# A change to a kernel

A Trainium2 kernel in raw Bass. Each change is traced through the code before it is run; then its result is given, and at the end why.

## The inputs

From the reference program:

~~~python
kernel_name = 'mk_macaron_d1_jaxref_r4_8deaf8'
~~~

The reference program's inputs, by name, type and shape:

~~~text
L0_attn_h: float32 [2, 2048, 256]
L0_attn_down_w: float32 [64, 256]
L0_attn_up_w: float32 [256, 64]
L0_attn_conv_w: float32 [3, 64, 4]
L0_attn_conv_b: float32 [3, 64]
L0_attn_Wr_w: float32 [3, 64, 64]
L0_attn_Wr_b: float32 [3, 64]
L0_attn_Wi_w: float32 [3, 64, 64]
L0_attn_Wi_b: float32 [3, 64]
L0_attn_log_a: float32 [3, 64]
L0_attn_out_w: float32 [3, 64, 64]
L0_attn_norm_w: float32 [3, 64]
L0_ffn_Wr: float32 [256, 8]
L0_ffn_br: float32 [8]
L0_ffn_ln_g: float32 [256]
L0_ffn_ln_b: float32 [256]
L0_ffn_W1: float32 [8, 256, 1024]
L0_ffn_b1: float32 [8, 1024]
L0_ffn_W2: float32 [8, 1024, 256]
L0_ffn_b2: float32 [8, 256]
~~~

## The kernel

This version passes the check below. Parts that the changes do not touch are left out, as marked.

~~~python
from contextlib import ExitStack, nullcontext
import concourse.bass as bass
from concourse import mybir
ALU = mybir.AluOpType
ACT = mybir.ActivationFunctionType
F32 = mybir.dt.float32
BF16 = mybir.dt.bfloat16
I32 = mybir.dt.int32
AX = mybir.AxisListType
ds = bass.ds
P = 128
LN_EPS = 1e-5
RMS_EPS = 1e-6
LOG1P_TERMS = 8
SUB = 24
LN_POW = [984, 1272, 1657, 1969]
LN_WIDE = [1008, 1297, 1681, 1971]
LN_LOGITS = [4080, 5161, 6816, 8377]
LN_KEEP_LOGITS = [1032, 1276, 1705, 2114]
DOWN = [4081, 5162, 6817, 8378]
KEEP_DOWN = [1033, 1278, 1707, 2115]
LN_MOMENTS = [[984, 985], [1272, 1273], [1656, 1657], [1968, 1969]]
LN_TRANSPOSE = [[3984, 4032], [5112, 5136], [6624, 6672], [8232, 8256]]
LN_KEEP = [[984, 1008], [1273, 1275], [1657, 1704], [2042, 2112]]
UP = [[5664, 5736], [7392, 7680], [8736, 8856], [10368, 10440]]
ADD = [[1417, 1440], [1850, 1874], [2209, 2211], [2593, 2616]]
SPREAD = [[4082, 5163, 6818, 8424], [4608, 5810, 7682, 9168], [5160, 6528, 8233, 9840]]
RESCALE = [[1009, 1299, 1729, 2093], [1152, 1444, 1875, 2280], [1296, 1612, 2064, 2429]]
TAP = [[1034, 1321, 1752, 2117], [1176, 1465, 1924, 2282], [1277, 1656, 2043, 2472]]
CONVOLVE = [[1032, 1344, 1752, 2137], [1153, 1464, 1877, 2304], [1298, 1680, 2066, 2472]]
GATES = [[4224, 5496, 7104, 8641], [4776, 5976, 7684, 9312], [5208, 6819, 8376, 10008]]
TANH = [[1056, 1368, 1800, 2161], [1177, 1512, 1925, 2328], [1320, 1706, 2113, 2496]]
GATE_INPUT = [[1080, 1392, 1800, 2210], [1224, 1512, 1970, 2352], [1320, 1728, 2092, 2520]]
ROOT = [[1080, 1417, 1920, 2232], [1224, 1536, 1968, 2376], [1344, 1753, 2116, 2544]]
SCAN = [[1104, 1418, 1848, 2256], [1248, 1560, 2016, 2400], [1368, 1776, 2136, 2544]]
PROJECT = [[4512, 5760, 7440, 9072], [5088, 6336, 8160, 9672], [5568, 7200, 8640, 10296]]
SQUARES = [[1128, 1440, 1922, 2280], [1272, 1608, 2040, 2424], [1369, 1801, 2160, 2592]]
NORMS = [[4560, 5808, 7681, 9120], [5113, 6480, 8208, 9792], [5616, 7248, 8688, 10344]]
RMS_ROOT = [[1129, 1464, 1923, 2281], [1274, 1609, 2041, 2448], [1416, 1921, 2162, 2593]]
INVERSE = [[1128, 1442, 1873, 2259], [1274, 1610, 2042, 2427], [1416, 1849, 2208, 2592]]
R_POW = [[None, None, 0, 72], [1464, 1968, 2280, 2640]]
R_CHOOSE = [[None, None, 48, 97], [1488, 1972, 2328, 2688]]
R_EXP = [[None, None, 72, 120], [1513, 2016, 2329, 2736]]
R_RANKS = [[None, None, 264, 552], [6096, 8088, 9408, 10968]]
R_PLACE = [[None, None, 72, 120], [1536, 2040, 2376, 2736]]
R_COUNTS = [[None, None, 408, 648], [6264, 8209, 9600, 11040]]
R_KEEP_COUNTS = [[None, None, 96, 144], [1561, 2041, 2401, 2760]]
# ... lines 48 to 51 left out
R_TURN_LOGITS = [[None, None, None, 216], [5809, 7683, 9024, 10536]]
R_MOMENTS = [[[None, None], [None, None], [None, None], [1, 49]], [[1441, 1443], [1872, 1876], [2257, 2258], [2594,
    2617]]]
R_SCATTER = [[[None, None, None, None], [None, None, None, None], [73, 120, 168, 216], [264, 312, 360, 408]],
    [[1560, 1608, 1656, 1704], [2040, 2088, 2136, 2160], [2376, 2424, 2472, 2520], [2760, 2808, 2856, 2904]]]
TABLE_PARTS = [[[None, None, None, None, None, None], [168, 216, 217, 264, 265, None]], [[1584, 1608, 1609, 1611,
    1613, 1704], [2065, 2088, 2089, 2090, 2091, 2112], [2424, 2425, 2426, 2428, 2430, 2496], [2761, 2784, 2785,
    2786, 2787, None]]]
LAYER_COLUMNS = 0
EXP_LOG_A = 0
LOG_SIGMOID = 2
def macaron_block(nc, h, down_w, up_w, conv_w, conv_b, gate_r_w, gate_r_b, gate_i_w, gate_i_b, log_a, out_w, norm_w,
                  router_w, router_b, ln_g, ln_b, w1_in, b1_in, w2_in, b2_in, out):
    NB, L, D = h.shape
    NT = NB * L // P
    NC = 4
    HC = NC // 2
    TPC = L // NC // P
    CH = L // NC
    KD = D // P
    E = router_w.shape[1]
    F = w1_in.shape[2]
    FC = F // P
    NL, DO = conv_b.shape
    T = NB * L
    NTH = NT // 2
    TH = T // 2
    FFNS = 2
    REGION = T + P
    PART = E * (P - 1)
    FULL = -(-(TH - PART) // P)
    EARLY = ((FULL,), (4, 9, 8))
    UPTO = ((1, NC - 1), tuple(range(NC)))
    FIRST = [[sum(e[:s]) for s in range(len(e) + 1)] for e in EARLY]
    TAKEN = (P * FULL, T - T // NC - PART)
    LAST = [(T - t + PART) // P for t in TAKEN]
    FIXED = (NT, NT)
    SLOTS = [FIRST[p][-1] + LAST[p] for p in range(FFNS)]
    COUNT = [list(e) + [LAST[p]] for p, e in enumerate(EARLY)]
    WITH = (FULL + E, (TH + PART) // P, (T - T // NC + PART) // P)
    PLACE = [[i + sum(b <= i for b in FIRST[0][1:]) for i in range(SLOTS[0])]]
    PLACE.append([PLACE[0][-1] + 1 + i + sum(b <= i for b in FIRST[1]) for i in range(SLOTS[1])])
    ENTRIES = max(map(max, COUNT))
    TABLES = [(p, s) for p in range(FFNS) for s in range(len(COUNT[p]))]
    EAGER = 4
    LATER = E - EAGER
    W1S = 3
    WE = KD * F
    C_MEAN, C_RS, C_GATE, C_ID = D, D + 1, D + 2, D + 3
    RW = D + 4
    RING = 5
    NJ = NB * TPC
# ... lines 104 to 108 left out
    routed = [nc.dram_tensor(f"routed_rows{f}", [E * REGION, RW], F32, kind="Internal").ap() for f in range(FFNS)]
    x_mid = nc.dram_tensor("x_middle", [T, D], F32, kind="Internal").ap()
    with ExitStack() as ctx:
        def sb(name, shape, dt=F32):
            return ctx.enter_context(nc.sbuf_tensor(name, shape, dt))
        def sem(name):
            return ctx.enter_context(nc.semaphore(name))
        def sems(name, n):
            return [sem(f"{name}{i}") for i in range(n)]
        bank = [ctx.enter_context(nc.psum_tensor(f"bank{i}", [P, 512], F32)) for i in range(8)]
# ... lines 119 to 122 left out
        rows_bcj = rows[:, :].rearrange("p (b c j w) -> p b c j w", b=NB, c=NC, j=TPC)
        ident = sb("ident", [P, P])
        wr = sb("wr", [P, KD * E])
        WC = P // (NB * KD)
# ... lines 127 to 133 left out
        NV = E * FC + 2 * KD + 5 * NL
        vec = sb("vec", [P, NV])
        V_G, V_B = E * FC, E * FC + KD
        V_CB, V_RB, V_IB, V_LA, V_NW = (E * FC + 2 * KD + i * NL for i in range(5))
        U_CB, U_RB, U_IB, U_LS, U_NW, NU = 4, 5, 6, 7, 8, 9
# ... lines 139 to 158 left out
        LARGE = NC * E * ENTRIES
# ... lines 160 to 163 left out
        NS = TPC * NB
        rms_s = sb("rms_s", [P, HC * NS])
        rms_i = sb("rms_i", [P, HC * NS])
        RAW_D = 3 * NL * P
# ... lines 168 to 210 left out
        SEG = max(max(COUNT[0][0] * 3, COUNT[1][-1], 2 * max(EARLY[1])) * E, LATER * COUNT[0][0])
# ... lines 212 to 230 left out
        res = [[sb(f"res{i}_{s}", [P, D]) for s in range(2)] for i in range(2)]
        b_in = [bank[0][:, s * D:(s + 1) * D] for s in range(2)]
        b_hid = [bank[1], bank[2]]
        b_out = [bank[3][:, s * D:(s + 1) * D] for s in range(2)]
        bk = [[bank[4], bank[5]], [bank[6], bank[7]]]
        s_par = sem("params_loaded")
        s_rt = sem("router_weights_loaded")
# ... lines 238 to 246 left out
        s_tp = sem("param_transposed")
        s_tpe = sem("param_kept")
# ... lines 249 to 304 left out
        N_PAR = 24
        block = ctx.enter_context(nc.Block())
        def tile_of(c, b, j, lo, n):
            return rows[:, (b * NC * TPC + c * TPC + j) * RW + lo:(b * NC * TPC + c * TPC + j) * RW + lo + n]
        def column_of(c, col):
            return rows_bcj[:, :, c, :, col]
        def tables_at(p, s):
            return TABLES.index((p, s)) + 1
        def slots_used(eng, p):
            eng.wait_ge(s_tab, tables_at(p, len(COUNT[p]) - 1))
            return eng.value_load(tab_used[p][0:1, 0:1], min_val=FIXED[p], max_val=SLOTS[p])
        def routed_sem(p, c):
            return s_sc[p][c // HC] if p == 0 else s_sc[p][c]
        def turn(l, c):
            return c // HC * NL + l + 1
        def expert_of(eng, p, i):
            return eng.value_load(tab_b[p][0:1, i:i + 1], min_val=0, max_val=(E - 1) * FC)
        def has_tile(eng, used, p, i):
            return nullcontext() if i < FIXED[p] else eng.If(used > i)
        @block.sync
        def _(sp):
            def second_weights(e):
                sp.dma_start(w2[:, e * WE:(e + 1) * WE].rearrange("p (c d) -> p c d", c=FC),
                             w2_rows[e * F:(e + 1) * F, :].rearrange("(c p) d -> p c d", p=P)).then_inc(s_w, 16)
            def load_parameters():
                n_par = [0]
                def load(dst, src):
                    sp.dma_start(dst, src).then_inc(s_par, 16)
                    n_par[0] += 1
                    if n_par[0] % 6 == 0:
                        second_weights(n_par[0] // 6 - 1)
# ... lines 336 to 353 left out
            def load_x(stage, c, sequences=range(NB)):
                src = x_in if stage == 0 else x_mid
                for b in sequences:
                    t0 = (b * NC + c) * TPC
                    sp.dma_start(rows_t[:, t0:t0 + TPC, 0:D],
                                 src[t0 * P:(t0 + TPC) * P, :].rearrange("(j p) d -> p j d", p=P)
                                 ).then_inc(s_x[stage][c * NB + b], 16)
            def empty_rows(r):
                sp.dma_start(routed[r].rearrange("(e q) w -> q e w", e=E)[0:P, :, :],
                             fill[:, None, :].to_broadcast([P, E, RW])).then_inc(s_fill[r], 16)
            def second_weights_by_use(k):
                eb = sp.value_load(later[0:1, k:k + 1], min_val=EAGER * FC, max_val=(E - 1) * FC)
                sp.dma_start(w2[:, ds(eb * (WE // FC), WE)].rearrange("p (c d) -> p c d", c=FC),
                             w2_rows[ds(eb * (F // FC), F), :].rearrange("(c p) d -> p c d", p=P)).then_inc(s_wl[k], 16)
            def slot_rows(p, i):
                row = sp.value_load(tab_row[p][0:1, i:i + 1], min_val=0, max_val=E * REGION - P)
                if i >= RING:
                    sp.wait_ge(m_s[p][i % RING], i // RING * 16)
                sp.dma_start(pay[p][i % RING][:, :], routed[p][ds(row, P), :]).then_inc(m_pay[p][i % RING], 16)
            def slot_weights(p, i):
                eb = expert_of(sp, p, i)
                if i >= W1S:
                    sp.wait_ge(m_h[p], 2 * (i - W1S) + 2)
                sp.dma_start(w1[i % W1S][:, :].rearrange("p (k f) -> p k f", k=KD),
                             w1_rows[ds(eb * (D // FC), D), :].rearrange("(k p) f -> p k f", p=P)
                             ).then_inc(m_w[p][i % W1S], 16)
            def next_weights(p, i):
                if i in FIRST[p]:
                    sp.wait_ge(s_tab, tables_at(p, FIRST[p].index(i)))
                slot_weights(p, i)
            def next_rows(p, i):
                if i in FIRST[p]:
# ... lines 386 to 388 left out
                    sp.wait_ge(s_tab, tables_at(p, s))
                    for c in range(UPTO[p][s - 1] + 1 if s else 0, UPTO[p][s] + 1):
                        of_sem = NTH * 16 if p == 0 else NJ * 16
                        sp.wait_ge(routed_sem(p, c), of_sem)
                    if i:
# ... lines 394 to 399 left out
            def results_stored(p, used):
                for k in range(RING):
                    sp.wait_ge(m_s[p][k], 16 * len(range(k, used, RING)))
            def first_pass():
                n = SLOTS[0]
                for i in range(n):
                    if i + W1S == FIXED[0]:
                        used = slots_used(sp, 0)
                    if i + W1S < n:
                        with has_tile(sp, used if i + W1S >= FIXED[0] else None, 0, i + W1S):
                            next_weights(0, i + W1S)
                    if i + RING - 1 < n:
                        with has_tile(sp, used if i + W1S >= FIXED[0] else None, 0, i + RING - 3):
                            next_rows(0, i + RING - 1)
                    if i + 2 < LATER:
                        second_weights_by_use(i + 2)
                    if i == 3:
                        empty_rows(0)
                    if i == FIRST[0][1]:
                        empty_rows(1)
                    if i in WITH:
                        for j in range(i - RING, i):
                            with has_tile(sp, used if i + W1S >= FIXED[0] else None, 0, j):
                                sp.wait_ge(m_s[0][j % RING], j // RING * 16 + 16)
                        load_x(1, WITH.index(i))
            def between_passes():
                used = slots_used(sp, 0)
                for i in range(EARLY[1][0]):
                    next_rows(1, i)
                for u in range(FIXED[0], SLOTS[0] + 1):
                    with sp.If(used == u):
                        for i in range(W1S):
                            last = max(j for j in range(u) if j % W1S == i)
                            sp.wait_ge(m_h[0], 2 * last + 2)
                            next_weights(1, i)
                        results_stored(0, u)
                load_x(1, NC - 1)
            def last_pass():
                n = SLOTS[1]
                for i in range(FIXED[1] - W1S):
                    next_weights(1, i + W1S)
                    next_rows(1, i + RING - 1)
                used = slots_used(sp, 1)
                def tail(i):
                    with sp.If(used == i):
                        results_stored(1, i)
                    if i < n:
                        with sp.If(used > i):
                            next_weights(1, i)
                            if i + 2 < n:
                                next_rows(1, i + 2)
                            tail(i + 1)
                next_rows(1, FIXED[1] + 1)
                tail(FIXED[1])
# ... lines 454 to 477 left out
        def _(pool):
            g = nc.gpsimd
            g.memset(ident[:, :], 0.0)
            pool.drain()
            g.affine_select(out=ident[:, :], in_=ident[:, :], compare_op=ALU.not_equal, fill=1.0, base=0,
                            pattern=[[-1, P]], channel_multiplier=1).then_inc(s_c1, 1)
            g.memset(tri_f[:, :], 1.0)
# ... lines 485 to 511 left out
            def powers(m, c):
                pool.wait_ge(s_mv[m], c + 1)
                k = m > 0 and m == LN
                n = NJ if k else 2 * NJ
                g.tensor_tensor(inv_std[k][c % 2][:, 0:n], var_eps[k][c % 2][:, 0:n], minus_half[:, 0:n], ALU.pow
                                ).then_inc(s_pow[m], 1)
            def route(f, c, part):
                pool.wait_ge(s_ds[f], c + 1)
                for k in range(2 * part, 2 * part + 2):
                    t = (k // TPC * NC + c) * TPC + k % TPC
                    g.indirect_dma_start(
                        out=routed[f], out_offset=bass.IndirectOffsetOnAxis(ap=dest[:, t:t + 1], axis=0),
                        in_=rows[:, t * RW:(t + 1) * RW], in_offset=None,
                        bounds_check=E * REGION - 1, oob_is_err=False).then_inc(routed_sem(f, c), 16)
            last_token = pool.to_reg(T - 1)
            def store(p, i):
                pool.wait_ge(m_r[p], i + 1)
                g.indirect_dma_start(
                    out=x_out if p else x_mid,
                    out_offset=bass.IndirectOffsetOnAxis(ap=pay[p][i % RING][:, C_ID:C_ID + 1].bitcast(I32), axis=0),
                    in_=res[p][i % 2][:, :], in_offset=None, bounds_check=last_token, oob_is_err=False
                ).then_inc(m_s[p][i % RING], 16)
            def beside(at):
                for k in range(SUB * at, SUB * (at + 1)):
                    for c in range(NC):
                        if k == LN_POW[c]:
                            powers(LN, c)
                        for f, m in ((0, R1), (1, R2)):
                            if k == R_POW[f][c]:
                                powers(m, c)
                            for part in range(NJ // 2):
                                if k == R_SCATTER[f][c][part]:
                                    route(f, c, part)
            def half_through(p, i):
                pool.wait_ge(m_h[p], i * 2 + 1)
            def first_pass():
                n = SLOTS[0]
                for i in range(n + 2):
                    if i in FIRST[0][1:]:
                        beside(2 * (PLACE[0][i] - 1))
                    if i == FIXED[0]:
                        used = slots_used(pool, 0)
                    if i >= 2:
                        with has_tile(pool, used if i >= FIXED[0] else None, 0, i - 2):
                            store(0, i - 2)
                    if i < n:
                        beside(2 * PLACE[0][i])
                        with has_tile(pool, used if i >= FIXED[0] else None, 0, i):
                            half_through(0, i)
                        beside(2 * PLACE[0][i] + 1)
            def last_pass():
                n = SLOTS[1]
                for i in range(FIXED[1]):
                    if i in FIRST[1]:
                        beside(2 * (PLACE[1][i] - 1))
                    if i >= 2:
                        store(1, i - 2)
                    beside(2 * PLACE[1][i])
                    half_through(1, i)
                    beside(2 * PLACE[1][i] + 1)
                used = slots_used(pool, 1)
                def tail(i):
                    with pool.If(used == i):
                        store(1, i - 2)
                        store(1, i - 1)
                    if i < n:
                        with pool.If(used > i):
                            store(1, i - 2)
                            tail(i + 1)
                tail(FIXED[1])
# ... lines 582 to 591 left out
        def _(dve):
# ... lines 593 to 602 left out
            for n in range(NB * KD):
                last = v.tensor_copy(pick[n * WC:n * WC + E, n // KD * E:n // KD * E + E], ident[n * WC:n * WC + E, n * WC:n * WC + E])
            last.then_inc(s_c2, 1)
            dve.wait_ge(s_c1, 3)
            def moments(m, c, part):
                k = int(m == LN)
                mvs, ve = mv[k][c % 2], var_eps[k][c % 2]
                if m != R2:
                    dve.wait_ge(s_x[m][c * NB + part], 16)
                    tiles = [(part, j) for j in range(TPC)]
                else:
                    tiles = [(b, 2 * part + j) for j in range(2) for b in range(NB)]
                dve.drain()
# ... lines 616 to 629 left out
            def wide(c):
                dve.wait_ge(s_pow[LN], c + 1)
                if c >= HC:
                    dve.wait_ge(r_y[c % 2], turn(NL - 1, c - HC))
                    dve.drain()
                rs = inv_std[1][c % 2][:, 0:NJ].rearrange("p (b j) -> p j b", b=NB)
                v.tensor_copy(r_a_b[c % 2].rearrange("p (j b n) -> p j b n", b=NB, n=DO),
                              rs[:, :, :, None].to_broadcast([P, TPC, NB, DO])).then_inc(r_si[c % 2], 1)
            def centre_down():
                dve.wait_ge(s_par, 16 * N_PAR)
                raw = rec[0:DO, RAW_D:RAW_D + D]
                v.tensor_reduce(mean_d[0:DO, 0:1], raw, AX.X, ALU.add)
                dve.drain()
                v.scalar_tensor_tensor(out=raw, in0=mean_d[0:DO, 0:1].to_broadcast([DO, D]), scalar=-1.0 / D, in1=raw,
                                       op0=ALU.mult, op1=ALU.add).then_inc(s_dnc, 1)
            def centre_router():
                dve.wait_ge(s_rt, 16)
                dve.wait_ge(s_wrc, 1)
                v.scalar_tensor_tensor(out=wr_c[:, :].rearrange("p (k w) -> p k w", k=KD)[:, :, 0:E],
                                       in0=bank[3][:, None, 0:E].to_broadcast([P, KD, E]), scalar=-1.0 / D,
                                       in1=wr[:, :].rearrange("p (k e) -> p k e", k=KD), op0=ALU.mult, op1=ALU.add
                                       ).then_inc(s_wrk, 1)
            def jx(a):
                return a[:, :].rearrange("p (j e) -> p j e", e=E)
            def per_e(a):
                return a[:, None, :].to_broadcast([P, NJ, E])
            def per_j(a):
                return a[:, :, None].to_broadcast([P, NJ, E])
# ... lines 658 to 712 left out
            def keep_counts(f, c):
                dve.wait_ge(s_cnt[f], c + 1)
                v.tensor_copy(cnt_c[:, c, :], bk[c % 2][0][:, 2 * NJ * E:2 * NJ * E + E]).then_inc(s_kept[f], 1)
                dve.drain()
            def tables(f, s, part):
                n, upto = COUNT[f][s], UPTO[f][s]
                last = s + 1 == len(COUNT[f])
                c0 = 0 if f == 0 else upto
                classes = upto + 1 - c0
                kinds = classes + (1 if f and not last else 0)
                m = kinds * E
                i0 = FIRST[f][s]
                rw, tb, of = (t[f][:, i0:i0 + n] for t in (tab_row, tab_b, tab_off))
                large = m * n > SEG
                bs = (beyond_l if large else beyond_s)[:, 0:n * (m - 1)].rearrange("p (t e) -> p t e", e=m - 1)
                jp = (jump_l if large else jump_s)[:, 0:n * (m - 1)].rearrange("p (t e) -> p t e", e=m - 1)
                def by_kind(a):
                    return a[:, 0:m].rearrange("p (k e) -> p k e", e=E)
                def for_kinds(a):
                    return a[:, None, :].to_broadcast([P, kinds, E])
                if part == 0:
                    if s == 0:
                        v.memset(done[:, :], 0.0)
                        v.tensor_copy(row_done[:, :], e_base[:, :])
                        dve.drain()
                    left = (classes - 1 if not last else classes) * E
                    whole = slice(left, left + E)
                    if not last:
# ... lines 741 to 855 left out
            def layer_columns():
                dve.wait_ge(s_tpe, 1)
                v.tensor_copy(lay_l[:, :, U_CB], vec[:, V_CB:V_CB + NL])
                v.tensor_copy(lay_l[:, :, U_NW], vec[:, V_NW:V_NW + NL])
                v.tensor_scalar(lay_l[:, :, U_RB], vec[:, V_RB:V_RB + NL], 0.5, None, ALU.mult)
                v.tensor_scalar(lay_l[:, :, U_IB], vec[:, V_IB:V_IB + NL], 0.5, None, ALU.mult)
                v.scalar_tensor_tensor(out=a0, in0=la, scalar=-1.0, in1=la, op0=ALU.mult, op1=ALU.max).then_inc(s_absla, 1)
# ... lines 863 to 882 left out
            def unit(l, u):
                return lay[:, l * NU + u:l * NU + u + 1]
            def convolve(l, c):
                cc = c % 2
                seq = seq_b[cc]
                if c == 0:
                    v.memset(seq[:, 0:3], 0.0)
                else:
                    v.tensor_copy(seq[:, 0:3], past_cols[:, l * 3:l * 3 + 3])
                dve.wait_ge(r_c0[c % 2], turn(l, c))
# ... lines 893 to 900 left out
            def gate_input(l, c):
                cc = c % 2
                dve.wait_ge(r_t[c % 2], turn(l, c))
                v.scalar_tensor_tensor(out=r_ti_b[cc], in0=r_ti_b[cc], scalar=1.0, in1=r_x_b[cc], op0=ALU.add, op1=ALU.mult)
                dve.drain()
                dve.wait_ge(r_ti[c % 2], turn(l, c))
                v.tensor_scalar(r_x_b[cc], r_a_b[cc], 1.0, 0.0, ALU.subtract, ALU.min)
                dve.drain()
                v.scalar_tensor_tensor(out=r_x_b[cc], in0=r_a_b[cc], scalar=1.0, in1=r_x_b[cc], op0=ALU.add, op1=ALU.mult
                                       ).then_inc(r_q[c % 2], 1)
            def scan(l, c):
                cc = c % 2
                dve.wait_ge(r_gt[c % 2], turn(l, c))
                v.tensor_tensor(r_x_b[cc], r_x_b[cc], r_ti_b[cc], ALU.mult)
                dve.drain()
                prev = 0.0 if c == 0 else state[:, l:l + 1]
                v.tensor_tensor_scan(r_a_b[cc], r_a_b[cc], r_x_b[cc], prev, ALU.mult, ALU.add).then_inc(r_h[c % 2], 1)
                dve.drain()
                v.tensor_copy(state[:, l:l + 1], r_a_b[cc][:, CH - 1:CH])
            def inverse(l, c):
                cc = c % 2
                dve.wait_ge(r_sr[c % 2], turn(l, c))
                one = slice(cc * NS, (cc + 1) * NS)
                v.reciprocal(rms_i[:, one], rms_s[:, one])
                dve.drain()
                if l == NL - 1:
                    return
                v.tensor_copy(r_a_b[cc].rearrange("p (g n) -> p g n", n=DO), rms_i[:, one, None].to_broadcast([P, NS, DO])
                              ).then_inc(r_si[c % 2], 1)
            def rescale(l, c):
                cc = c % 2
                dve.wait_ge(r_rb[c % 2], turn(l, c))
                if l == 0:
                    dve.wait_ge(s_seq, c + 1)
                v.tensor_tensor(seq_b[cc][:, 3:3 + CH], r_ti_b[cc], bk[cc][0][:, :], ALU.mult).then_inc(r_xx[c % 2], 1)
            def add_recurrence(c, hh):
                cc = c % 2
                dve.wait_ge(s_up, c * 2 + hh + 1)
                for j in range(2):
                    for b in range(NB):
                        r = tile_of(c, b, 2 * hh + j, 0, D)
                        f = cc * NS + (2 * hh + j) * NB + b
                        last = v.scalar_tensor_tensor(out=r, in0=bk[cc][b][:, j * D:(j + 1) * D], scalar=rms_i[:, f:f + 1],
                                                      in1=r, op0=ALU.mult, op1=ALU.add)
                last.then_inc(s_add, 1)
# ... lines 946 to 984 left out
            def norm(p, i):
                dve.wait_ge(m_pay[p][i % RING], i // RING * 16 + 16)
                if i >= 2:
                    dve.wait_ge(m_xt[p], i - 1)
                a = pay[p][i % RING]
                v.tensor_scalar(mn[p][i % 2][:, :], a[:, 0:D], a[:, C_MEAN:C_MEAN + 1], a[:, C_RS:C_RS + 1],
                                ALU.subtract, ALU.mult).then_inc(m_xn[p], 1)
                token = a[:, C_ID:C_ID + 1].bitcast(I32)
                v.tensor_tensor(token, token, tab_off[p][:, i:i + 1], ALU.add)
            def activate(p, i):
                eb = expert_of(dve, p, i)
                dve.wait_ge(m_h[p], i * 2 + 2)
                for c in range(FC // 2, FC):
                    last = v.tensor_scalar(act_t[i % 2][:, c * P:(c + 1) * P], b_hid[1][:, c % 4 * P:(c % 4 + 1) * P],
                                           vec[:, ds(eb + c, 1)], 0.0, ALU.add, ALU.max)
                last.then_inc(m_a[p], 1)
# ... lines 1001 to 1013 left out
            def begin_stage(p, i):
                if i >= 2:
                    finish(p, i - 2)
                beside(2 * (PLACE[p][i] - 1))
                norm(p, i)
                norm(p, i + 1)
            def next_norm(p, i):
                if i < SLOTS[p] and i not in FIRST[p] and i - 1 not in FIRST[p]:
                    norm(p, i)
            def next_finish(p, i):
                if i >= 0 and i + 1 not in FIRST[p][1:]:
                    finish(p, i)
            def slot_in_front(p, i):
                if i in FIRST[p][1:]:
                    finish(p, i - 1)
                else:
                    next_finish(p, i - 2)
            def first_pass():
                n = SLOTS[0]
                for i in range(n + 2):
                    if i in FIRST[0][1:]:
                        begin_stage(0, i)
                    if i < FIXED[0]:
                        slot_in_front(0, i)
                        next_norm(0, i + 2)
                        beside(2 * PLACE[0][i])
                        activate(0, i)
                        beside(2 * PLACE[0][i] + 1)
                        continue
                    if i == FIXED[0]:
                        used = slots_used(dve, 0)
                    with has_tile(dve, used, 0, i - 2):
                        finish(0, i - 2)
                    if i < n:
                        if i + 2 < n:
                            with dve.If(used > i):
                                norm(0, i + 2)
                        beside(2 * PLACE[0][i])
                        with dve.If(used > i):
                            activate(0, i)
                        beside(2 * PLACE[0][i] + 1)
            def last_pass():
                n = SLOTS[1]
                for i in range(FIXED[1]):
                    if i in FIRST[1]:
                        begin_stage(1, i)
                    slot_in_front(1, i)
                    next_norm(1, i + 2)
                    beside(2 * PLACE[1][i])
                    activate(1, i)
                    beside(2 * PLACE[1][i] + 1)
                used = slots_used(dve, 1)
                def tail(i):
                    with dve.If(used == i):
                        finish(1, i - 2)
                        finish(1, i - 1)
                    if i < n:
                        with dve.If(used > i):
                            finish(1, i - 2)
                            next_norm(1, i + 2)
                            activate(1, i)
                            tail(i + 1)
                tail(FIXED[1])
# ... lines 1077 to 1100 left out
        def _(act):
            a = nc.scalar
            def parameters():
                act.wait_ge(s_tp, 1)
                a.activation(vec[:, :], bank[0][:, 0:NV], ACT.Copy).then_inc(s_tpe, 1)
                for m in range(3):
                    a.activation(rec_t[:, m * NL * P:(m + 1) * NL * P], bank[1 + m][:, 0:NL * P], ACT.Copy)
                a.activation(down_t[:, :], bank[0][:, P:P + KD * DO], ACT.Copy)
                a.activation(up_t[:, :], bank[0][:, 2 * P:2 * P + D], ACT.Copy)
                for b in range(NB):
                    last = a.activation(up_r[b * DO:(b + 1) * DO, b * E:(b + 1) * E],
                                        bank[1][b * DO:(b + 1) * DO, NL * P:NL * P + E], ACT.Copy)
                last.then_inc(s_tpe, 1)
            def exp_log_a():
                act.wait_ge(s_absla, 1)
                a.activation(logs[:, 8:8 + NL], logs[:, 0:NL], ACT.Exp, scale=-1.0).then_inc(s_expla, 1)
            def keep(m, c, part):
                for n in range(2 * part, 2 * part + 2):
                    act.wait_ge(s_tr[m], c * 4 + n + 1)
                    if n == 0 and (m, c) != (R1, 0):
                        if c == 0:
                            act.wait_ge(s_lg[R1], NC)
                        else:
                            act.wait_ge(s_lg[m], c)
                            if m == LN:
                                act.wait_ge(s_dn, c)
                    a.activation(xn_t[:, n // KD, n % KD, :], bk[c % 2][n % 2][:, :], ACT.Copy).then_inc(s_te[m], 1)
            def keep_logits(m, c):
                act.wait_ge(s_lg[m], c + 1)
                if c >= HC:
                    act.wait_ge(s_ls[m], c - 1)
                elif m == LN:
                    act.wait_ge(s_ls[R1], NC - HC + c + 1)
                a.activation(lg_t[c % 2][:, :], bk[c % 2][0][:, :], ACT.Copy).then_inc(s_lk[m], 1)
            def exponentials(f, c):
                act.wait_ge(s_ex[f], c + 1)
                a.activation(expo[c % 2][:, :], below[c % 2][:, :], ACT.Exp).then_inc(s_exd[f], 1)
            def keep_down(c):
                act.wait_ge(s_dn, c + 1)
                if c >= HC:
                    act.wait_ge(s_ls[1], c - 1)
                a.activation(r_ti_b[c % 2], bk[c % 2][1][:, :], ACT.Copy).then_inc(s_seq, 1)
            def unit(l, u):
                return lay[:, l * NU + u:l * NU + u + 1]
            def tap(l, c):
                act.wait_ge(r_xx[c % 2], turn(l, c))
                if (l, c) == (0, 0):
                    act.wait_ge(s_lsd, 1)
                a.activation(r_x_b[c % 2], seq_b[c % 2][:, 3:3 + CH], ACT.Identity, scale=unit(l, 3), bias=unit(l, U_CB)
                             ).then_inc(r_c0[c % 2], 1)
            def gates(l, c):
                cc = c % 2
                act.wait_ge(r_g[c % 2], turn(l, c))
                for b in range(NB):
                    o = NB - 1 - b
                    last = a.activation(r_ti_b[cc][b * DO:(b + 1) * DO, :], bk[cc][1][o * DO:(o + 1) * DO, :], ACT.Tanh,
                                        scale=0.5, bias=unit(l, U_IB)[o * DO:(o + 1) * DO, :])
                last.then_inc(r_t[c % 2], 1)
                a.activation(r_a_b[cc], bk[cc][0][:, :], ACT.Tanh, scale=0.5, bias=unit(l, U_RB))
                act.drain()
                a.activation(r_a_b[cc], r_a_b[cc], ACT.Exp, scale=unit(l, U_LS), bias=unit(l, U_LS)).then_inc(r_ti[c % 2], 1)
            def root(l, c):
                act.wait_ge(r_q[c % 2], turn(l, c))
                a.activation(r_x_b[c % 2], r_x_b[c % 2], ACT.Sqrt, scale=-0.25).then_inc(r_gt[c % 2], 1)
            def squares(l, c):
                cc = c % 2
                act.wait_ge(r_y[c % 2], turn(l, c))
                a.activation(r_x_b[cc], bk[cc][0][:, :], ACT.Square)
                a.activation(r_ti_b[cc], bk[cc][0][:, :], ACT.Copy, scale=unit(l, U_NW)).then_inc(r_yk[c % 2], 1)
            def rms_root(l, c):
                cc = c % 2
                act.wait_ge(r_ss[c % 2], turn(l, c))
                a.activation(rms_s[:, cc * NS:(cc + 1) * NS], bk[cc][1][:, 0:NS], ACT.Sqrt, scale=1.0 / DO,
                             bias=eps_rms[:, :]).then_inc(r_sr[c % 2], 1)
# ... lines 1175 to 1204 left out
            def affine(p, i):
                act.wait_ge(m_xt[p], i + 1)
                for k in range(KD):
                    last = a.activation(mn_t[p][i % 2][:, k * P:(k + 1) * P], b_in[i % 2][:, k * P:(k + 1) * P],
                                        ACT.Identity, scale=vec[:, V_G + k:V_G + k + 1], bias=vec[:, V_B + k:V_B + k + 1])
                last.then_inc(m_xk[p], 1)
            def activate(p, i):
                eb = expert_of(act, p, i)
                act.wait_ge(m_h[p], i * 2 + 1)
                if i >= 2:
                    act.wait_ge(m_y[p], i - 1)
                for c in range(FC // 2):
                    last = a.activation(act_t[i % 2][:, c * P:(c + 1) * P], b_hid[0][:, c * P:(c + 1) * P], ACT.Relu,
                                        bias=vec[:, ds(eb + c, 1)])
                last.then_inc(m_b[p], 1)
            def begin_stage(p, i):
                beside(2 * (PLACE[p][i] - 1))
                act.wait_ge(s_tab, tables_at(p, FIRST[p].index(i)))
                affine(p, i)
            def next_affine(p, i):
                if i < SLOTS[p] and i not in FIRST[p]:
                    affine(p, i)
            def first_pass():
                n = SLOTS[0]
                for i in range(n):
                    if i in FIRST[0][1:]:
                        begin_stage(0, i)
                    if i == FIXED[0]:
                        used = slots_used(act, 0)
                    if i < FIXED[0]:
                        next_affine(0, i + 1)
                        beside(2 * PLACE[0][i])
                        activate(0, i)
                    else:
                        with act.If(used > i):
                            next_affine(0, i + 1)
                            activate(0, i)
                    beside(2 * PLACE[0][i] + 1)
            def last_pass():
                n = SLOTS[1]
                for i in range(FIXED[1]):
                    if i in FIRST[1]:
                        begin_stage(1, i)
                    next_affine(1, i + 1)
                    beside(2 * PLACE[1][i])
                    activate(1, i)
                    beside(2 * PLACE[1][i] + 1)
                used = slots_used(act, 1)
                def tail(i):
                    if i < n:
                        with act.If(used > i):
                            next_affine(1, i + 1)
                            activate(1, i)
                            tail(i + 1)
                tail(FIXED[1])
# ... lines 1260 to 1276 left out
        def _(pe):
            t = nc.tensor
            def parameters():
                pe.wait_ge(s_par, 16 * N_PAR)
                for k in range(KD):
                    t.matmul(bank[1][:, NL * P:NL * P + E], rec[:, RAW_D + D + k * P:RAW_D + D + (k + 1) * P],
                             wr_c[:, k * WC:k * WC + E], start=k == 0, stop=k == KD - 1)
                t.transpose(bank[0][:, 0:NV], vec_rows, ident[0:NV, 0:NV])
                for m in range(3):
                    for l in range(NL):
                        o = (m * NL + l) * P
                        t.transpose(bank[1 + m][:, l * P:(l + 1) * P], rec[:, o:o + P], ident[:, :])
                pe.wait_ge(s_dnc, 1)
                for k in range(KD):
                    t.transpose(bank[0][:, P + k * DO:P + (k + 1) * DO], rec[0:DO, RAW_D + k * P:RAW_D + (k + 1) * P],
                                ident[0:DO, 0:DO])
                for k in range(KD):
                    last = t.transpose(bank[0][:, 2 * P + k * P:2 * P + (k + 1) * P],
                                       rec[:, RAW_D + D + k * P:RAW_D + D + (k + 1) * P], ident[:, :])
                last.then_inc(s_tp, 1)
            def transposes(m, c, part):
                cc = c % 2
                pe.wait_ge(s_x[m][c * NB + part], 16)
                if part == 0:
                    if c >= HC:
                        pe.wait_ge(s_kept[m], c - 1)
                    elif m == LN:
                        pe.wait_ge(s_kept[R1], NC - HC + c + 1)
                for n in range(2 * part, 2 * part + 2):
                    if n >= 2:
                        pe.wait_ge(s_te[m], c * 4 + n - 1)
                    b, k = n // KD, n % KD
                    for j in range(TPC):
                        last = t.transpose(bk[cc][n % 2][:, j * P:(j + 1) * P], tile_of(c, b, j, k * P, P), ident[:, :])
                    last.then_inc(s_tr[m], 1)
            def router_sums():
                pe.wait_ge(s_rt, 16)
                for k in range(KD):
                    last = t.matmul(bank[3][:, 0:E], ones_f, wr[:, k * E:(k + 1) * E], start=k == 0, stop=k == KD - 1)
                last.then_inc(s_wrc, 1)
            def logits(m, c):
                pe.wait_ge(s_te[m], c * 4 + 4)
                for b in range(NB):
                    for k in range(KD):
                        n = b * KD + k
                        last = t.matmul(bk[c % 2][0][n * WC:(n + 1) * WC, :], wr_c[:, k * WC:(k + 1) * WC], xn_t[:, b, k, :],
                                        start=True, stop=True)
                last.then_inc(s_lg[m], 1)
            def turn_logits(f, c):
                cc = c % 2
                pe.wait_ge(s_lk[f], c + 1)
                if f:
                    pe.wait_ge(s_add, c * 2 + 2)
                o = bk[cc][1][:, 0:NJ * E].rearrange("p (b j e) -> p b j e", b=NB, j=TPC)
                for j in range(TPC):
                    last = t.matmul(o[:, :, j, :], lg_t[cc][:, j * P:(j + 1) * P],
                                    pick[:, :].rearrange("p (b e) -> p b e", b=NB), start=True, stop=True)
                if f:
                    for j in range(TPC):
                        last = t.matmul(bk[cc][1][:, NJ * E + j * NB * E:NJ * E + (j + 1) * NB * E],
                                        r_ti_b[cc][:, j * P:(j + 1) * P], up_r[:, :], start=True, stop=True)
                last.then_inc(s_ls[f], 1)
            def ranks(f, c):
                pe.wait_ge(s_oh[f], c + 1)
                o3 = bk[c % 2][0][:, NJ * E:2 * NJ * E].rearrange("p (e j) -> p e j", e=E)
                t.matmul(o3, tri[:, :], onehot, start=True, stop=False)
                t.matmul(o3, ones[:, :], sums_t[:, :, 0:NJ], start=False, stop=True).then_inc(s_rk[f], 1)
            def counts(f, c):
                pe.wait_ge(s_seen[f], c + 1)
                o = bk[c % 2][0][:, 2 * NJ * E:2 * NJ * E + E]
                t.matmul(o.rearrange("p (e o) -> p e o", o=1), ones[:, :], seen, start=True, stop=True).then_inc(s_cnt[f], 1)
            def down(c):
                pe.wait_ge(s_te[LN], c * 4 + 4)
                for k in range(KD):
                    for b in range(NB):
                        last = t.matmul(bk[c % 2][1][b * DO:(b + 1) * DO, :], down_t[:, k * DO:(k + 1) * DO],
                                        xn_t[:, b, k, :], start=k == 0, stop=k == KD - 1)
                last.then_inc(s_dn, 1)
            def gates(l, c):
                pe.wait_ge(r_xc[c % 2], turn(l, c))
                for m, b in ((1, 0), (1, 1), (0, 0), (0, 1)):
                    o = (m * NL + l) * P + b * DO
                    to = (b + m) % NB
                    last = t.matmul(bk[c % 2][m][to * DO:(to + 1) * DO, :], rec_t[b * DO:(b + 1) * DO, o:o + DO],
                                    r_x_b[c % 2][b * DO:(b + 1) * DO, :], start=True, stop=True)
                last.then_inc(r_g[c % 2], 1)
            def project(l, c):
                pe.wait_ge(r_h[c % 2], turn(l, c))
                o = (2 * NL + l) * P
                t.matmul(bk[c % 2][0][:, :], rec_t[:, o:o + P], r_a_b[c % 2], start=True, stop=True).then_inc(r_y[c % 2], 1)
            def norms(l, c):
                pe.wait_ge(r_yk[c % 2], turn(l, c))
                for j in range(TPC):
                    last = t.matmul(bk[c % 2][1][:, j * NB:(j + 1) * NB], r_x_b[c % 2][:, j * P:(j + 1) * P], half_sel[:, :],
                                    start=True, stop=True)
                last.then_inc(r_ss[c % 2], 1)
            def spread(l, c):
                pe.wait_ge(r_si[c % 2], turn(l, c))
                if l == 0:
                    pe.wait_ge(s_lk[LN], c + 1)
                for j in range(TPC):
                    last = t.transpose(bk[c % 2][0][:, j * P:(j + 1) * P], r_a_b[c % 2][:, j * P:(j + 1) * P], ident[:, :])
                last.then_inc(r_rb[c % 2], 1)
            def up(c, hh):
                pe.wait_ge(r_sr[c % 2], turn(NL - 1, c))
                if hh:
                    pe.wait_ge(s_add, c * 2 + 1)
                for j in range(2):
                    jj = 2 * hh + j
                    for b in range(NB):
                        last = t.matmul(bk[c % 2][b][:, j * D:(j + 1) * D],
                                        r_ti_b[c % 2][b * DO:(b + 1) * DO, jj * P:(jj + 1) * P],
                                        up_t[b * DO:(b + 1) * DO, :], start=True, stop=True)
                last.then_inc(s_up, 1)
            def beside(at):
                for k in range(SUB * at, SUB * (at + 1)):
                    for c in range(NC):
                        for part in range(2):
                            if k == LN_TRANSPOSE[c][part]:
                                transposes(LN, c, part)
                            if k == UP[c][part]:
                                up(c, part)
                            if c == NC - 1 and k == R1_TRANSPOSE[part]:
                                transposes(R1, c, part)
                        if c == NC - 1 and k == R1_LOGITS:
                            logits(R1, c)
                        if k == LN_LOGITS[c]:
                            logits(LN, c)
                        if k == DOWN[c]:
                            down(c)
                        for l in range(NL):
                            if k == SPREAD[l][c]:
                                spread(l, c)
                            if k == GATES[l][c]:
                                gates(l, c)
                            if k == PROJECT[l][c]:
                                project(l, c)
                            if k == NORMS[l][c]:
                                norms(l, c)
                        for f in range(FFNS):
                            if k == R_TURN_LOGITS[f][c]:
                                turn_logits(f, c)
                            if k == R_RANKS[f][c]:
                                ranks(f, c)
                            if k == R_COUNTS[f][c]:
                                counts(f, c)
            def in_motion(n):
                for _ in range(n):
                    t.matmul(b_hid[1][:, 0:P], ident[:, :], ident[:, :], start=True, stop=True)
            def turn_input(p, i):
                pe.wait_ge(m_xn[p], i + 1)
                if i:
                    pe.wait_ge(m_xk[p], i)
                for k in range(KD):
                    last = t.transpose(b_in[i % 2][:, k * P:(k + 1) * P], mn[p][i % 2][:, k * P:(k + 1) * P], ident[:, :])
                last.then_inc(m_xt[p], 1)
            def first_product(p, i, q):
                half = q // 2
                if q == 0:
                    pe.wait_ge(m_xk[p], i + 1)
                    pe.wait_ge(m_w[p][i % W1S], i // W1S * 16 + 16)
                if q % 2 == 0 and i:
                    pe.wait_ge(m_a[p] if half else m_b[p], i)
                for c in range(q * 2, q * 2 + 2):
                    for k in range(KD):
                        last = t.matmul(b_hid[half][:, c % 4 * P:(c % 4 + 1) * P],
                                        w1[i % W1S][:, k * F + c * P:k * F + (c + 1) * P],
                                        mn_t[p][i % 2][:, k * P:(k + 1) * P], start=k == 0, stop=k == KD - 1)
                if q % 2:
                    last.then_inc(m_h[p], 1)
            def second_product(p, i, q, eb):
                if q == 0:
                    pe.wait_ge(m_b[p], i + 1)
                    pe.wait_ge(m_a[p], i + 1)
                    if i:
                        pe.wait_ge(m_yk[p], i)
                for c in range(q * 2, q * 2 + 2):
                    last = t.matmul(b_out[i % 2], act_t[i % 2][:, c * P:(c + 1) * P],
                                    w2[:, ds(eb * (WE // FC) + c * D, D)], start=c == 0, stop=c == FC - 1)
                if q == 3:
                    last.then_inc(m_y[p], 1)
            def second_expert(p, i):
                if p == 0 and i < LATER:
                    if i == 0:
                        pe.wait_ge(s_w, 16 * EAGER)
                    pe.wait_ge(s_wl[i], 16)
                return expert_of(pe, p, i)
            def second_products(p, i):
                eb = second_expert(p, i)
                for q in range(4):
                    second_product(p, i, q, eb)
            def begin_stage(p, i):
                beside(8 * (PLACE[p][i] - 1))
                if i == 0:
                    pe.wait_ge(s_tab, tables_at(p, 0))
                    turn_input(p, i)
                else:
                    eb = second_expert(p, i - 1)
                    for q in range(4):
                        if q == 2:
                            pe.wait_ge(s_tab, tables_at(p, FIRST[p].index(i)))
                            turn_input(p, i)
                        second_product(p, i - 1, q, eb)
                        beside(8 * (PLACE[p][i] - 1) + 1 + q)
            def next_input(p, i):
                if i < SLOTS[p] and i not in FIRST[p]:
                    turn_input(p, i)
            def fixed_slot(p, i):
                if i in FIRST[p] and (p, i) != (0, 0):
                    begin_stage(p, i)
                next_input(p, i + 1)
                for q in range(4):
                    first_product(p, i, q)
                    beside(8 * PLACE[p][i] + q)
                if i in FIRST[p]:
                    for q in range(4, 8):
                        beside(8 * PLACE[p][i] + q)
                    return
                eb = second_expert(p, i - 1)
                for q in range(4):
                    second_product(p, i - 1, q, eb)
                    beside(8 * PLACE[p][i] + 4 + q)
            def first_pass():
                n = SLOTS[0]
                for i in range(FIXED[0]):
                    fixed_slot(0, i)
                used = slots_used(pe, 0)
                for i in range(FIXED[0], n + 1):
                    if i < n:
                        for h in range(2):
                            with pe.If(used > i):
                                if h == 0:
                                    next_input(0, i + 1)
                                for q in (2 * h, 2 * h + 1):
                                    first_product(0, i, q)
                            for q in (2 * h, 2 * h + 1):
                                beside(8 * PLACE[0][i] + q)
                    for h in range(2):
                        with has_tile(pe, used, 0, i - 1):
                            eb = second_expert(0, i - 1)
                            for q in (2 * h, 2 * h + 1):
                                second_product(0, i - 1, q, eb)
                        if i < n:
                            for q in (4 + 2 * h, 5 + 2 * h):
                                beside(8 * PLACE[0][i] + q)
            def last_pass():
                n = SLOTS[1]
                for i in range(FIXED[1]):
                    fixed_slot(1, i)
                used = slots_used(pe, 1)
                def tail(i):
                    with pe.If(used == i):
                        second_products(1, i - 1)
                    if i < n:
                        with pe.If(used > i):
                            next_input(1, i + 1)
                            for q in range(4):
                                first_product(1, i, q)
                            second_products(1, i - 1)
                            tail(i + 1)
                tail(FIXED[1])
            pe.wait_ge(s_c1, 1)
            in_motion(7)
            for part in range(2):
                transposes(R1, 0, part)
            pe.wait_ge(s_c2, 1)
            router_sums()
            pe.wait_ge(s_wrk, 1)
            logits(R1, 0)
            transposes(R1, 1, 0)
            turn_logits(0, 0)
            transposes(R1, 1, 1)
            logits(R1, 1)
            ranks(0, 0)
            turn_logits(0, 1)
            counts(0, 0)
            ranks(0, 1)
            transposes(R1, 2, 0)
            counts(0, 1)
            transposes(R1, 2, 1)
            parameters()
            logits(R1, 2)
            turn_logits(0, 2)
            pe.wait_ge(s_tpe, 2)
            pe.wait_ge(s_tab, 1)
            in_motion(4)
            turn_input(0, 0)
            first_pass()
            last_pass()
_INS = ["L0_attn_h", "L0_attn_down_w", "L0_attn_up_w", "L0_attn_conv_w", "L0_attn_conv_b", "L0_attn_Wr_w",
        "L0_attn_Wr_b", "L0_attn_Wi_w", "L0_attn_Wi_b", "L0_attn_log_a", "L0_attn_out_w", "L0_attn_norm_w",
        "L0_ffn_Wr", "L0_ffn_br", "L0_ffn_ln_g", "L0_ffn_ln_b", "L0_ffn_W1", "L0_ffn_b1", "L0_ffn_W2", "L0_ffn_b2"]
def kernel(**inputs):
    import numpy as _np
    import concourse.bacc as _bacc
    from concourse import mybir as _mybir
    from concourse.bass_utils import run_bass_kernel_spmd as _run
    nc = _bacc.Bacc("TRN2", target_bir_lowering=False, num_devices=1)
    arrays, args = {}, []
    for name in _INS:
        a = _np.ascontiguousarray(inputs[name])
        arrays[f"in_{name}"] = a
        args.append(nc.dram_tensor(f"in_{name}", a.shape, _mybir.dt.from_np(a.dtype), kind="ExternalInput").ap())
    x = arrays["in_L0_attn_h"]
    args.append(nc.dram_tensor("out_x", x.shape, _mybir.dt.from_np(x.dtype), kind="ExternalOutput").ap())
    macaron_block(nc, *args)
    return _run(nc, [arrays], core_ids=[0]).results[0]["out_x"]
~~~

## The check

Each version is built for the chip and then run in the instruction-level simulator with its race detector on. The run must end, and the outputs must be finite and agree with the reference within bounds. A version can fail by a data race, a semaphore race, a deadlock, NaN or inf, wrong values, a read of memory that it has not written, or a refusal by the build. The simulator fills memory that was never written with NaN and refuses most reads of bytes that still belong to an earlier tile. The race detector takes semaphore waits and drains, with what follows from them, as order. Queue order serves between TensorE's matmuls and transposes, except in the row-tile case below; on another engine it does not order a compute instruction's write after an earlier compute instruction's read, whatever the distance. It also counts as data races, when nothing orders them, two engines on one PSUM bank and 32-partition quadrant, reads included; two matmuls from different row tiles of one tiling mode into one bank and quadrant; and two Pool instructions in which different Q7 cores both read or both write the same 16 partitions, the cores being counted from each operand's start partition. A wait on an engine's compute instruction covers its earlier compute instructions. Most reads of SBUF or PSUM bytes last written under another tensor's name are refused, padding included.

## Change 1, to the kernel above

~~~diff
--- before.py
+++ after.py
@@ -1420,9 +1420,9 @@
                                 ranks(f, c)
                             if k == R_COUNTS[f][c]:
                                 counts(f, c)
-            def in_motion(n):
+            def in_motion(n, bank=None):
                 for _ in range(n):
-                    t.matmul(b_hid[1][:, 0:P], ident[:, :], ident[:, :], start=True, stop=True)
+                    t.matmul((b_hid[1] if bank is None else bank)[:, 0:P], ident[:, :], ident[:, :], start=True, stop=True)
             def turn_input(p, i):
                 pe.wait_ge(m_xn[p], i + 1)
                 if i:
@@ -1556,11 +1556,11 @@
             transposes(R1, 2, 1)
             parameters()
             logits(R1, 2)
-            turn_logits(0, 2)
+            in_motion(30, b_in[1])
             pe.wait_ge(s_tpe, 2)
             pe.wait_ge(s_tab, 1)
-            in_motion(4)
             turn_input(0, 0)
+            turn_logits(0, 2)
             first_pass()
             last_pass()
 _INS = ["L0_attn_h", "L0_attn_down_w", "L0_attn_up_w", "L0_attn_conv_w", "L0_attn_conv_b", "L0_attn_Wr_w",
~~~

### Trace

1. The diff, hunk by hunk.
 - `in_motion` gains a parameter `bank`. The default target stays `b_hid[1][:, 0:P]`, bank 2.
 - At the end of the PE block, `turn_logits(0, 2)` moves from before `pe.wait_ge(s_tpe, 2)` to after `turn_input(0, 0)`.
 - `in_motion(4)`, after both waits, goes. `in_motion(30, b_in[1])` arrives before both waits. It touches bank 0, `ident` and no semaphore.

2. Shapes. `bk[cc][n % 2][:, :]` holds TPC*P = 512 columns, so TPC = 4. A bank is 512 fp32, and `b_in` splits bank 0 into two slices of D. `transposes` uses four values of n with NB = 2, so KD = 2 and D = 256. `b_in[1]` is `bank[0][:, 256:512]`, and the new matmuls write columns 256:384 on all 128 partitions. Inside `in_motion` the parameter shadows the outer list `bank`, but the body needs only the parameter and `b_hid`. The matmul is fp32, 128 by 128, into PSUM: legal. `ident` was ordered by `pe.wait_ge(s_c1, 1)`.

3. Does the moved `turn_logits(0, 2)` make a cycle? It waits `s_lk[0] >= 3`, from ACT's `keep_logits(R1, 2)`. In front of it now stand `s_tpe >= 2`, `s_tab >= 1` and `m_xn[0] >= 1`. `UPTO[0][0]` is 1, so the first table needs classes 0 and 1 only. `R_CHOOSE[0][2]` is 48, so the DVE consumer of these logits belongs to `beside` at index 2, after the first slot has begun. ACT's `affine(0, 0)` waits `m_xt[0] >= 1`, which the moved call does not precede. `keep_logits(R1, 2)` had to run before any affine already, because the old order had `turn_logits` before `turn_input`. No cycle shows.

4. Does the move disturb data? The call reads `lg_t[0]` and writes bank 5, columns 0:NJ*E. Between the old and new places PE issues only the bank 0 matmuls and `turn_input(0, 0)`, which writes `b_in[0]`, bank 0 columns 0:256. `ranks(0, 2)` comes at k = 264, inside `first_pass`. Bank 5 sees no new PE neighbour, so the move stands.

5. Who else holds bank 0 at the new `in_motion`? PE's `parameters()` just wrote it: `bank[0][:, 0:NV]`, `bank[0][:, P + k * DO:...]`, and `bank[0][:, 2 * P + k * P:2 * P + (k + 1) * P]`, which is columns 256:384 for k = 0 and 384:512 for k = 1. The last transpose increments `s_tp`. ACT then waits `s_tp >= 1` and reads `bank[0][:, 0:NV]`, `bank[0][:, P:P + KD * DO]` and finally `a.activation(up_t[:, :], bank[0][:, 2 * P:2 * P + D], ACT.Copy)`. Columns 256:384 are the first half of the `up_t` source. The new matmuls overwrite them with identity times identity.

6. Is ACT's read ordered before that write? The wait made for it, `pe.wait_ge(s_tpe, 2)`, stands after the new call. The old `in_motion(4)` was behind it, as `turn_input(0, 0)` still is. Between `parameters()` and the matmuls, PE's only wait is in `logits(R1, 2)`: `s_te[R1] >= 12`, from ACT's `keep(R1, 2, 1)`.

7. Could that wait close it? Only if ACT issues `parameters()` before `keep(R1, 2, 1)`, since a wait on an ACT instruction covers its earlier ones. ACT's opening sequence is left out. `keep(R1, 2, 1)` needs `s_tr[R1]` up to 12, raised by `transposes(R1, 2, 1)`, which PE issues before its own `parameters()`. The matching ACT order keeps these transposes first and reads the parameters afterwards; the separate `s_tpe` wait fits that order. Under it, `s_te` at 12 says nothing about the `up_t` copy. The removed `turn_logits(0, 2)` also had a wait, `s_lk[0] >= 3`, in front of that point; it is now behind the matmuls and gives no order to them.

8. Consequences. The first of the 30 matmuls needs nothing after `logits(R1, 2)`, while ACT still has the vector copy, three `rec_t` copies and `down_t` to do before `up_t`. PE writes bank 0 while ACT reads the same bank in every quadrant. The Trainium skill's PSUM page calls this a `PSUM_COLLISION` even for disjoint columns, and here columns 256:384 are the same bytes. If the overwrite wins, half of `up_t` becomes identity and values are wrong too, but the detector meets the unordered pair first.

9. Remaining place: `turn_input(0, 0)` after the 30 matmuls is PE after PE on bank 0, in queue order, and still behind `s_tpe >= 2`. `turn_input(0, 1)` rewrites `b_in[1]` with transposes before ACT reads it, so no identity data lingers there.

10. Forecast: the moved `turn_logits` is harmless. The matmuls into `b_in[1]` ahead of the `s_tpe` wait race ACT's reads of bank 0, a data race and bank conflict. The remaining doubt is the unprinted ACT order.

Verdict before the run: it fails with a data race (chance of passing: 9 in 100).

### Result

The version failed with a data race.

~~~text
PsumBankConflict: PSUM bank conflict (core 0): Activation READ(bank0) and the earlier PE WRITE(bank0) both use PSUM bank 0, partitions 0-31, and nothing orders them: the earlier instruction is PE instruction #106 and engine Activation is only synchronized with PE instructions through #95.
Prior Instruction I-15388 :  PE Matmult out=[dt.float32@bank0_set+256:[[512, 128], [1, 128]]] in=[dt.float32@ident_set:[[128, 128], [1, 128]], dt.float32@ident_set:[[128, 128], [1, 128]]] start_tensor_calc=True stop_tensor_calc=True tile_size=(128, 128) tile_position=(0, 0) 
Current Instruction I-11557 : ACT Activation wait:S[param_transposed]>=1 out=[dt.float32@vec_set:[[83, 128], [1, 83]]] in=[dt.float32@bank0_set:[[512, 128], [1, 83]], 0, 1, 0] func=ActivationFunctionType.Copy  update:S[param_kept]++1
~~~

## Trying a fix

Steps 5 to 8 found this. PE #106, writing `bank0_set+256`, is a matmul of `in_motion(30, b_in[1])`; ACT's `vec_set` copy follows PE only through #95. A repair can put these writes behind `pe.wait_ge(s_tpe, 2)`. Retargeting to `b_hid[1]` would hit bank 2, which ACT also reads.

~~~diff
--- before.py
+++ after.py
@@ -1557,6 +1557,6 @@
             parameters()
             logits(R1, 2)
+            pe.wait_ge(s_tpe, 2)
             in_motion(30, b_in[1])
-            pe.wait_ge(s_tpe, 2)
             pe.wait_ge(s_tab, 1)
             turn_input(0, 0)
~~~

`s_tpe` at 2 covers the `up_r` copy and every earlier ACT read of bank 0, so the 30 matmuls follow them while still standing before the `s_tab` wait. ACT's next printed use of bank 0, `affine(0, 0)`, waits for `m_xt`, raised after them. No semaphore count changes. The remaining risk is a fault of the moved `turn_logits(0, 2)` that the first message hid, such as an unprinted consumer ahead of the first table; the printed schedule shows none. Chance of passing: 91 in 100.

The patched version passed the check.

The run confirms that the filler matmuls are ordered behind ACT's reads and that the moved `turn_logits(0, 2)` hides no second fault; the patched version was not run on a chip. The patch cures the fault. It gives up the overlap of the 30 matmuls with ACT's parameter copies. Bank 5 is another likely target ahead of the wait: `s_te[R1] >= 12` covers ACT's reads there, but DVE's are left out.

## Why change 1 failed

The deciding rule, in the check's text and the Trainium skill's PSUM page, is one bank and quadrant, not one address: the reported pair shares no bytes. Before the change no matmul touched bank 0 between `parameters()` and the waits, and `pe.wait_ge(s_tpe, 2)` stood in front of the next write there. On a chip an overlap in time raises `PSUM_COLLISION` and corrupts data, by the same page; no chip run exists.

The trace in hindsight. The forecast was right. Steps 5 and 6 decided it: bank 0 is still ACT's source, and the wait that releases it comes after the write. Step 7 rested on a guess about ACT's left-out opening order; the message settles that nothing orders the vector copy and the matmul. Step 8 covered the reported pair through the same-bank rule, though its emphasis lay on `up_t`, a pair no message names. The patched version keeps the moved `turn_logits(0, 2)` and passes, which agrees with steps 3 and 4.

To carry over. When filler matmuls are moved or retargeted, list every engine still reading any column of the target PSUM bank, and check that the wait releasing that bank stands before the filler, not after it.
